# A change to a kernel

A Trainium2 kernel in raw Bass. Each change is traced through the code before it is run; then its result is given, and at the end why.

## The inputs

From the reference program:

~~~python
kernel_name = 'mk_xattn_ffn_d1_seqx_r4_61f9c6'
~~~

The reference program's inputs, by name, type and shape:

~~~text
x: float32 [4, 1024, 256]
ctx_1024: float32 [4, 77, 256]
L0_xattn_Wq: float32 [256, 256]
L0_xattn_bq: float32 [256]
L0_xattn_Wk: float32 [256, 256]
L0_xattn_bk: float32 [256]
L0_xattn_Wv: float32 [256, 256]
L0_xattn_bv: float32 [256]
L0_xattn_Wo: float32 [256, 256]
L0_xattn_bo: float32 [256]
L0_ffn_w_fc: float32 [1024, 256]
L0_ffn_b_fc: float32 [1024]
L0_ffn_w_proj: float32 [256, 1024]
L0_ffn_b_proj: float32 [256]
~~~

## The kernel

This version passes the check below. Parts that the changes do not touch are left out, as marked.

~~~python
from contextlib import ExitStack
import concourse.bass as bass
from concourse import mybir
ALU = mybir.AluOpType
ACT = mybir.ActivationFunctionType
AX = mybir.AxisListType
F32 = mybir.dt.float32
BF16 = mybir.dt.bfloat16
I32 = mybir.dt.int32
P = 128
T = 512
S = T // P
# ... lines 13 to 19 left out
        self.i, self.off = i, off
# ... lines 21 to 29 left out
    def at(self, d):
        return Tile(self.i, self.off + d)
# ... lines 32 to 34 left out
        self.b2, self.b1, self.a1, self.a2 = n >= 2, n >= 1, n < last, n < last - 1
tile = Tile
def wait(eng, sem, value):
    if isinstance(value, int) and value <= 0:
        return
    eng.wait_ge(sem, value)
def wait_apart(eng, sem, value, passed):
    wait(eng, sem, value)
    if not isinstance(value, int):
        eng.sem_inc(passed, 1)
# ... lines 45 to 47 left out
def add_magic(v, mag):
    vb, mb = by_block(v, mag)
    return vb, vb, mb, ALU.add
def sub_magic(v, mag, dst):
    vb, mb = by_block(v, mag)
    return dst.rearrange("p (b k) -> p b k", k=32), vb, mb, ALU.subtract
def xattn_ffn(nc, x, ctx_in, Wq, bq, Wk, bk, Wv, bv, Wo, bo, w_fc, b_fc, w_proj, b_proj, out):
    B, SEQ, D = x.shape
    KEYS = ctx_in.shape[1]
    H, DH = 16, 16
    HID = w_fc.shape[0]
    KC = D // P
    G = 2
    PAIRS = H // 2
    MAIN = 64
    SLOT = 16
    KP = MAIN + SLOT
    REST = KEYS - MAIN
    MC = HID // P
    NT = B * SEQ // T
    NB = D // 32
    assert (D, H * DH, T * 2, KC, MC) == (256, D, SEQ, 2, 8) and 0 < REST <= SLOT
    x_t = x.rearrange("b s d -> (b s) d").rearrange("(t p s) d -> t p s d", p=P, s=S)
    out_t = out.rearrange("b s d -> (b s) d").rearrange("(t p s) d -> t p s d", p=P, s=S)
    ctx_rows = ctx_in.rearrange("b k d -> (b k) d")
    CR = B * KEYS
    CONSTS = 11
    es = ExitStack()
    with es:
        def sb(name, shape, dt=F32):
            return es.enter_context(nc.sbuf_tensor(name, shape, dt))
        def sem(name):
            return es.enter_context(nc.semaphore(name))
        ident = sb("ident", [P, P])
# ... lines 82 to 85 left out
        b_qk = sb("b_qk", [P, 2, G])
# ... lines 87 to 89 left out
        head_mask = sb("head_mask", [P, 8], BF16)
        kblk = sb("kblk", [P, B, G, 4, 2 * KEYS], BF16)
        k_all = sb("k_all", [98, B, PAIRS, 2 * KP], BF16)
        k_rest = sb("k_rest", [98, PAIRS, 2 * SLOT], BF16)
        move = sb("move", [P, 4, 5 * 32], BF16)
        v_main = sb("v_main", [P, B, D])
        v_rest = sb("v_rest", [P, B, D])
        v_st = sb("v_st", [P, G, 2 * P])
        pair_head = sb("pair_head", [P, 2])
        parity = sb("parity", [P, 2])
        one_main = sb("one_main", [P, 2 * DH])
        one_rest = sb("one_rest", [P, P])
        one_row = sb("one_row", [1, P])
        bv_row = sb("bv_row", [1, D])
        stage_b = sb("stage_b", [P, MC * D + 2 * HID])
        wf_nat, wp_nat = stage_b[:, 0:MC * D], stage_b[:, MC * D:]
        hq = stage_b[:, :].bitcast(BF16).rearrange("p (u m n) -> p u m n", u=2, n=T)
        stage_c = sb("stage_c", [P, 4 * 2 * D])
        w_nat = stage_c[:, :].rearrange("p (w o d) -> p w o d", w=4, o=2)
        wf_q = stage_c[:, :].bitcast(BF16)[:, 0:MC * D]
        wp_q = stage_c[:, :].bitcast(BF16)[:, MC * D:]
        wf_mag = sb("wf_mag", [P, MC * D // 32])
        wfT = sb("wfT", [P, KC, MC, P], BF16)
        wpT = sb("wpT", [P, MC, D], BF16)
        neg_wsum = sb("neg_wsum", [P, D], BF16)
        x_in = sb("x_in", [P, 2, S, D])
        x_bo = sb("x_bo", [P, 2, S, D])
        stats1 = sb("stats1", [P, S, 6])
        mv1 = sb("mv1", [P, S, 2])
        rstd1 = sb("rstd1", [P, S])
        bias1 = sb("bias1", [P, S])
        stage_a = sb("stage_a", [P, 2 * MC * T])
        stack = stage_a[:, 0:PAIRS * T].bitcast(BF16).rearrange("p (u j n) -> p u j n", u=2, n=T)
# ... lines 123 to 137 stand in the diff
        q_lo = sb("q_lo", [P, G, T], BF16)
        neg_max = sb("neg_max", [P, S, H], BF16)
        maxT = sb("maxT", [H, T], BF16)
# ... lines 141 to 146 stand in the diff
        bias2 = sb("bias2", [P, S])
        xn2 = sb("xn2", [P, S * D])
        mag2 = sb("mag2", [P, S * NB])
        xq = sb("xq", [P, S * D], BF16)
        xqT = sb("xqT", [P, KC, NT * T], BF16)
# ... lines 152 to 156 left out
        ps = es.enter_context(nc.psum_tensor("ps", [P, 8, 512], F32))
        ps_bf = ps[:, :, :].rearrange("p b n -> p (b n)").bitcast(BF16).rearrange("p (b n) -> p b n", b=8)
        s_w = [sem(f"{n}_loaded") for n in ("wk", "wv", "wq", "wo")]
        s_ctx, s_bqk, s_bv, s_bias, s_wf, s_wp = (sem(f"{n}_loaded") for n in ("ctx", "bias_qk", "bias_v", "bias", "wf", "wp"))
        s_x = [sem(f"x_loaded{u}") for u in range(2)]
        s_qst = [sem(f"q_stacked{u}") for u in range(2)]
        s_mst = [sem(f"max_stacked{u}") for u in range(2)]
        s_vst = [sem(f"v_placed{g}") for g in range(G)]
        s_out = [sem(f"out_stored{u}") for u in range(2)]
        s_past_act = sem("waits_past_act")
        s_past_dve, s_past_sp = sem("waits_past_dve"), sem("waits_past_sp")
        s_eye = sem("eye_made")
        s_const = sem("constants_made")
        s_one = sem("ones_made")
        s_tw = sem("w_transposed")
        s_tc = sem("ctx_transposed")
        s_cw = sem("wT_copied")
        s_cc = sem("ctxT_copied")
        s_sel = sem("max_rows_made")
        s_mv = sem("move_made")
        s_cv = sem("ctx_for_v_ready")
# ... lines 178 to 180 left out
        s_k = sem("k_done")
        s_v = sem("v_done")
        s_khi = sem("k_hi_ready")
        s_klo = sem("k_lo_ready")
        s_kblk = sem("kblk_ready")
        s_vn = sem("v_nat_ready")
        s_wq = sem("weights_quantised")
        s_wqs = sem("weight_quant_step")
# ... lines 189 to 199 left out
        s_qlo = sem("q_lo_ready")
# ... lines 201 to 226 left out
        s_mb = sem("mag_hid_ready")
        s_addp = sem("hq_by_pool_ready")
        s_addd = sem("hq_by_dve_ready")
        s_f2 = sem("ffn2_done")
# ... lines 231 to 236 stand in the diff
        def load_x(act, t):
            wait_apart(act, s_xn1, t.n - 1, s_past_act)
            wait_apart(act, s_xb, t.n - 1, s_past_act)
            act.dma_start(x_in[:, t.u, :, :], x_t[t.n, :, :, :]).then_inc(s_x[t.u], 16)
        def load_v(sp, b, g):
            for n, v in enumerate((v_main, v_rest)):
                sp.dma_start(v_st[:, g, n * P:(n + 1) * P], v[:, b, g * P:(g + 1) * P]).then_inc(s_vst[g], 16)
        def stack_q(sp, t):
            wait_apart(sp, s_sa, 10 * (t.n - 1), s_past_sp)
            for r, (q, ready) in enumerate(((q_hi, s_qhi), (q_lo, s_qlo), (q_hi, s_qhi))):
                if r < 2:
                    wait_apart(sp, ready, 2 * t.n + 2, s_past_sp)
                for jj in range(4):
                    sp.dma_start(stack[32 * r:32 * r + 32, t.u, jj:PAIRS:4, :],
                                 q[32 * jj:32 * jj + 32, :, :]).then_inc(s_qst[t.u], 16)
        def stack_max(sp, t):
            wait_apart(sp, s_mTc, t.n + 1, s_past_sp)
            sp.dma_start(stack[96:98, t.u, :, :], maxT[:, :]).then_inc(s_mst[t.u], 16)
        QDMA, MDMA = 12 * 16, 16
        def sp_step(sp, t):
            near = Near(t, NT - 1)
            if near.a1:
                stack_q(sp, t.at(1))
            if near.a1 and t.u == 1:
                wait_apart(sp, s_pv, 10 * t.n + 5, s_past_sp)
                load_v(sp, t.pair + 1, 0)
            if near.a1:
                stack_max(sp, t.at(1))
            if near.a1 and t.u == 1:
                wait_apart(sp, s_pv, 10 * t.n + 10, s_past_sp)
# ... lines 267 to 288 left out
        def pe_ffn2(pe, t, s):
# ... lines 290 to 295 left out
            dst = ps[:, 6 + s // 2, (s % 2) * D:(s % 2) * D + D]
# ... lines 297 to 301 left out
        def pe_step2(pe, t):
# ... lines 303 to 313 left out
            if not near.b1:
                wait(pe, s_xqTc, NT)
            if near.a1:
                pe_magic(pe, t.at(1))
        def phase2_tensor(pe):
            t, last = Tile(0, 0), Tile(0, NT - 1)
            pe.wait_ge(s_exp, 10 * NT)
            pe.wait_ge(s_wc, 2)
            pe_ffn1(pe, t, 0, 2)
            pe.wait_ge(s_att, 2 * NT)
            pe_ffn1(pe, t, 2, 4)
            pe.wait_ge(s_x1, NT - 1)
# ... lines 326 to 333 left out
            pe.wait_ge(s_xqTc, NT - 1)
            pe_magic(pe, t)
            pe.wait_ge(s_x1, NT)
# ... lines 337 to 340 left out
        def act_gelu(act, t, lo, hi):
            for m in range(lo, hi):
# ... lines 343 to 347 left out
                nc.scalar.activation(hid[:, t.u, m, :], ps[:, m % 4, :], ACT.Gelu, bias=b_hid[:, m:m + 1]).then_inc(s_gelu, 1)
        def act_pow(act, t):
            wait(act, s_pt, 3 * t.n + 3)
            wait(act, s_mr, t.n)
            nc.scalar.activation(pow_all[:, :, :].rearrange("p s (b q) -> p s b q", q=4),
                                 pow_tok[:, :].rearrange("p (s b) -> p s b", s=S).unsqueeze(3).to_broadcast([P, S, 32, 4]), ACT.Copy).then_inc(s_pa, 1)
        def act_mag(act, t):
            wait(act, s_mr, t.n + 1)
            wait(act, s_f2, t.n - 1)
            nc.scalar.activation(mag_hid[:, t.u, :], ps[:, 5, :], ACT.Copy).then_inc(s_mb, 1)
# ... lines 358 to 369 left out
        def phase2_scalar(act):
# ... lines 371 to 373 left out
            act.wait_ge(s_pv, 10 * NT)
# ... lines 375 to 398 left out
        def quantise_hid(eng, engine, t, lo, hi, done):
            wait(eng, s_mb, t.n + 1)
            wait(eng, s_f2, t.n - 1)
            engine.tensor_tensor(hq[:, t.u, lo:hi, :], hid[:, t.u, lo:hi, :],
                                 mag_hid[:, t.u, :].unsqueeze(1).to_broadcast([P, hi - lo, T]), ALU.add).then_inc(done, 1)
        def dve_y(dve, t):
# ... lines 405 to 407 left out
            nc.vector.tensor_tensor(y[:, t.u, :, :].rearrange("p s d -> p (s d)"),
                                    ps[:, 6:8, :].rearrange("p b n -> p (b n)"),
                                    x1[:, bass.ds(t.n * (S * D), S * D)], ALU.add).then_inc(s_y, 1)
# ... lines 411 to 435 left out
        def pool_x1b(pool, t):
            nc.gpsimd.tensor_tensor(x1[:, bass.ds(t.n * (S * D), S * D)].rearrange("p (s d) -> p s d", d=D),
                                    x1[:, bass.ds(t.n * (S * D), S * D)].rearrange("p (s d) -> p s d", d=D),
                                    bp_all[:, :].unsqueeze(1).to_broadcast([P, S, D]), ALU.add).then_inc(s_x1b, 1)
        def pool_step2(pool, t):
            for lo, hi in BY_POOL if Near(t, NT - 1).a1 else LAST_BY_POOL:
                quantise_hid(pool, nc.gpsimd, t, lo, hi, s_addp)
            if not Near(t, NT - 1).b2:
                pool_x1b(pool, Tile(0, NT - 2 + t.off))
        def phase2_sync(sp):
            with sp.Fori(0, NT // 2) as i:
                for off in range(2):
                    t = tile(i, off)
                    wait_apart(sp, s_y, t.n + 1, s_past_sp)
                    sp.dma_start(out_t[t.n, :, :, :], y[:, t.u, :, :]).then_inc(s_out[t.u], 16)
            for u in range(2):
                sp.wait_ge(s_out[u], 16 * (NT // 2 + 1))
        def steps(eng, step):
            step(eng, Tile(0, 0))
            step(eng, Tile(0, 1))
            with eng.Fori(0, NT // 2 - 2) as i:
                step(eng, Tile(i, 2))
                step(eng, Tile(i, 3))
            step(eng, Tile(0, NT - 2))
            step(eng, Tile(0, NT - 1))
# ... lines 461 to 472 stand in the diff
                    sp.dma_start(b_qk[:, n, g:g + 1], b[g * P:(g + 1) * P].rearrange("(p o) -> p o", o=1)).then_inc(s_bqk, 16)
            load_w(1, Wv)
            sp.dma_start(bv_row[:, :], bv.rearrange("(o d) -> o d", o=1)).then_inc(s_bv, 16)
            sp.dma_start(x_in[:, 1, :, :], x_t[1, :, :, :]).then_inc(s_x[1], 16)
            load_w(3, Wo)
            sp.dma_start(bo_all[:, :], bo.partition_broadcast(P)).then_inc(s_bias, 16)
            sp.dma_start(wf_nat[:, :], w_fc.rearrange("(p m) d -> p (m d)", m=MC)).then_inc(s_wf, 16)
            sp.dma_start(wp_nat[:, :].rearrange("p (o n) -> p o n", o=2),
                         w_proj.rearrange("(o p) n -> p o n", p=P)).then_inc(s_wp, 16)
            sp.dma_start(bp_all[:, :], b_proj.partition_broadcast(P)).then_inc(s_bias, 16)
            sp.dma_start(b_hid[:, :], b_fc.rearrange("(p m) -> p m", m=MC)).then_inc(s_bias, 16)
            for u in range(2):
# ... lines 485 to 491 stand in the diff
            wait(pool, step, 3 * t.n + 3)
            wait(pool, s_xn1 if mv is mv1 else s_xn2, t.n)
            nc.gpsimd.tensor_tensor(dst[:, :], mv[:, :, 1], neg_half[:, :], ALU.pow).then_inc(done, 1)
            wait(pool, done, 2 * t.n + 1)
            nc.gpsimd.tensor_tensor(bias[:, :], mv[:, :, 0], dst[:, :], ALU.mult).then_inc(done, 1)
        def add_bo(pool, t):
            wait(pool, s_x[t.u], 16 * (t.pair + 1))
            wait(pool, s_x1, t.n - 1)
            nc.gpsimd.tensor_tensor(x_bo[:, t.u, :, :], x_in[:, t.u, :, :],
                                    bo_all[:, :].unsqueeze(1).to_broadcast([P, S, D]), ALU.add).then_inc(s_xb, 1)
        def pool_xq(pool, t):
            wait(pool, s_qt2, 5 * t.n + 4)
# ... lines 504 to 509 stand in the diff
                rstd(pool, t.at(2), mv1, rstd1, bias1, s_ln1, s_rs1)
            if near.b2:
                pool_xq(pool, t.at(-2))
# ... lines 513 to 518 stand in the diff
        def _(pool):
            g = nc.gpsimd
            g.memset(ident[:, :], 0.0).then_inc(s_eye, 1)
            g.memset(ident_bf[:, :], 0.0).then_inc(s_eye, 1)
            g.memset(magic_eye[:, :], 0.0).then_inc(s_eye, 1)
            g.memset(neg_half[:, :], -0.5).then_inc(s_const, 1)
            for n, (m, v) in enumerate(((ident, 1.0), (ident_bf, 1.0), (magic_eye, MAGIC_BF))):
# ... lines 526 to 528 left out
            g.memset(head_mask[:, :], 1.0).then_inc(s_const, 1)
            g.memset(one_rest[:, :], 1.0).then_inc(s_const, 1)
            pool.wait_ge(s_const, 3)
            g.affine_select(out=head_mask[:, :], in_=head_mask[:, :], compare_op=ALU.is_ge, fill=0.0, base=0,
                            pattern=[[-DH, 8]], channel_multiplier=1).then_inc(s_const, 1)
            rest = one_rest[:, :].rearrange("p (j c) -> p j c", c=2 * DH)
# ... lines 535 to 537 left out
            g.affine_select(out=head_mask[:, :], in_=head_mask[:, :], compare_op=ALU.is_ge, fill=0.0, base=DH - 1,
                            pattern=[[DH, 8]], channel_multiplier=-1).then_inc(s_const, 1)
            g.affine_select(out=rest, in_=rest, compare_op=ALU.is_ge, fill=0.0, base=2 * REST - 1,
                            pattern=[[2 * SLOT, 4], [0, 2 * DH]], channel_multiplier=-1).then_inc(s_const, 1)
            g.memset(move[:, :, :], 0.0).then_inc(s_const, 1)
            g.memset(ctx_rest[:, :, :, :], 0.0).then_inc(s_const, 1)
# ... lines 544 to 546 left out
            g.memset(k_all[:, :, :, 2 * KEYS:].rearrange("p b j k -> p (b j) k"), 0.0).then_inc(s_const, 1)
            pool.wait_ge(s_const, CONSTS)
            rstd(pool, first, mv1, rstd1, bias1, s_ln1, s_rs1)
            rstd(pool, first.next, mv1, rstd1, bias1, s_ln1, s_rs1)
            pool.wait_ge(s_bias, 16 * 3)
            add_bo(pool, first)
            steps(pool, pool_step)
            last = Tile(0, NT - 1)
# ... lines 555 to 558 left out
        def pe_xT(pe, t):
            wait(pe, s_xn1, t.n + 1)
            wait(pe, s_qlo, 2 * t.n)
            wait(pe, s_x1, t.n - 2)
            for k in range(KC):
                for s in range(S):
                    i = nc.tensor.transpose(ps[:, MI + k, s * P:(s + 1) * P], xn1[:, s, k * P:(k + 1) * P], ident[:, :])
                i.then_inc(s_xT, 1)
        def pe_q(pe, t, g, k):
            wait(pe, s_xTc, 2 * t.n + 2)
            i = nc.tensor.matmul(ps[:, MI + g, :], wT[:, 2, k, g * P:(g + 1) * P], xnT[:, k, :],
                                 start=(k == 0), stop=(k == KC - 1))
            if k == KC - 1:
                i.then_inc(s_q, 1)
        def pe_q_but_last(pe, t):
            for g, k in ((0, 0), (0, 1), (1, 0)):
                pe_q(pe, t, g, k)
        def pe_max_scores(pe, t, n):
# ... lines 577 to 583 stand in the diff
                wait(pe, s_xqTc, t.n - 3)
            nc.tensor.matmul(ps[:, SB0 + f, 0:4 * KEYS], q_hi[:, g, s * P:(s + 1) * P],
                             kblk[:, t.pair, g, 2 * f:2 * f + 2, 0:2 * KEYS], start=True, stop=True).then_inc(s_sb, 1)
        def pe_maxT(pe, t):
# ... lines 588 to 591 left out
        def pe_scores(pe, t, n):
# ... lines 593 to 598 left out
            if j == 0:
                for jj in range(4):
                    i = nc.tensor.matmul(ps[32 * jj:32 * jj + 32, SA0 + n % 2, :], k_rest[:, 4 * g + jj, :],
                                         stack[0:98, t.u, 4 * g + jj, :], start=True, stop=True)
            else:
                i = nc.tensor.matmul(ps[:, SA0 + n % 2, :], k_all[0:98, t.pair, 4 * g + j - 1, 0:2 * MAIN],
                                     stack[0:98, t.u, 4 * g + j - 1, :], start=True, stop=True)
            i.then_inc(s_sa, 1)
        def pe_pv(pe, t, n, ones):
            g, j = n // 5, n % 5
            if j == 0:
                if not ones:
# ... lines 611 to 623 left out
        def pe_wo(pe, t, s, q_read=0):
            if s == 0:
                wait(pe, s_att, 2 * t.n + 2)
                wait(pe, s_qlo, q_read)
# ... lines 628 to 633 left out
        def pe_xqT(pe, t, mx_read):
            wait(pe, s_xq, t.n + 1)
            wait(pe, s_mx, mx_read)
            for k in range(KC):
                for s in range(S):
                    i = nc.tensor.transpose(ps_bf[:, SB0 + 1, k * T + s * P:k * T + (s + 1) * P],
                                            xq[:, s * D + k * P:s * D + (k + 1) * P], ident_bf[:, :])
            i.then_inc(s_xqT, 1)
        def pe_ffn_weights(pe, n):
            pe.wait_ge(s_wq, n + 1)
            pe.wait_ge(s_mTc, NT)
            pe.wait_ge(s_xqTc, NT - 3 + n)
            for f in range(2):
                if n:
                    pe.wait_ge(s_wc, 2)
                for m in range(8):
                    if n == 0:
                        src = wf_q.rearrange("p (m d) -> p m d", m=MC)[:, m, f * P:(f + 1) * P]
                    else:
                        src = wp_q.rearrange("p (o r m) -> p o m r", o=2, m=MC)[:, m % 2, 4 * f + m // 2, :]
                    i = nc.tensor.transpose(ps_bf[:, SB0 + f, m * P:(m + 1) * P], src, ident_bf[:, :])
                i.then_inc(s_wt, 1)
        def pe_step(pe, t):
            near = Near(t, NT - 1)
# ... lines 658 to 660 left out
            def max_units(*units):
                if near.a1:
                    for unit in units:
                        pe_max_scores(pe, t.at(1), unit)
            def products(n, between=()):
                pe_pv(pe, t, n, 0)
# ... lines 667 to 672 stand in the diff
            if not near.a1:
                pe_ffn_weights(pe, 0)
            products(0)
# ... lines 676 to 684 left out
            products(4)
            scores(6)
            max_units(4, 5)
# ... lines 688 to 694 stand in the diff
            scores(7)
            products(5)
            max_units(8, 9)
# ... lines 698 to 703 stand in the diff
            scores(9)
            products(7)
            products(8)
            if near.a1:
                pe_maxT(pe, t.at(1))
            products(9)
            if near.b2:
                pe_xqT(pe, t.at(-2), 16 * (t.n + 2) if near.a1 else 16 * NT)
            if not near.a1:
                pe_ffn_weights(pe, 1)
            if near.a2:
                pe_q_but_last(pe, t.at(2))
        def pe_wT(pe, n, bank, read):
            pe.wait_ge(s_w[n], 16)
            wait(pe, s_cw, read)
            for k in range(KC):
                for o in range(2):
                    i = nc.tensor.transpose(ps[:, bank, (2 * k + o) * P:(2 * k + o + 1) * P],
                                            w_nat[:, n, o, k * P:(k + 1) * P], ident[:, :])
            i.then_inc(s_tw, 1)
        def pe_move_k(pe, j):
            g, jj = j // 4, j % 4
            wait(pe, s_kall, 2 * (j - 1))
# ... lines 727 to 735 stand in the diff
            i.then_inc(s_v, 1)
        @block.tensor
        def _(pe):
            pe.wait_ge(s_eye, 6)
            pe.wait_ge(s_ctx, 32)
            for k in range(KC):
                for c in range(3):
                    r = min(P, CR - c * P)
# ... lines 744 to 749 stand in the diff
                for k in range(KC):
# ... lines 751 to 786 stand in the diff
            wait(act, s_q, 2 * t.n)
            wait(act, s_xT, 2 * t.n + k + 1)
            nc.scalar.activation(xnT[:, k, :], ps[:, MI + k, :], ACT.Copy).then_inc(s_xTc, 1)
        def act_qhi(act, t, g):
            wait(act, s_q, 2 * t.n + g + 1)
            if g == 0:
                wait(act, s_sb, 16 * t.n)
                prev_stacked(act, t)
            nc.scalar.activation(q_hi[:, g, :], ps[:, MI + g, :], ACT.Identity,
                                 bias=b_qk[:, 0, g:g + 1]).then_inc(s_qhi, 1)
        def prev_stacked(eng, t):
            if isinstance(t.n, int) and t.n == 0:
# ... lines 799 to 801 left out
        def act_maxT(act, t):
            wait(act, s_mT, t.n + 1)
            if not (isinstance(t.n, int) and t.n == 0):
                wait(act, s_mst[1 - t.u], MDMA * (t.pair + t.u))
            nc.scalar.activation(maxT[:, :], ps_bf[0:H, SB0, 0:T], ACT.Copy).then_inc(s_mTc, 1)
        def act_exp(act, t, n):
            wait(act, s_sa, 10 * t.n + n + 1)
            wait(act, s_pv, 10 * t.n + n - 4)
            nc.scalar.activation(prob[:, n % 5, :], ps[:, SA0 + n % 2, :], ACT.Exp, scale=DH ** -0.5).then_inc(s_exp, 1)
        def act_rsum(act, t, g):
            wait(act, s_pv, 10 * t.n + 5 * (g + 1))
            wait(act, s_rsum, 2 * t.n + g)
            nc.scalar.activation(ln_sum[:, :], ps[:, PVV + 1, :], ACT.Ln).then_inc(s_ln, 1)
# ... lines 815 to 817 left out
        def act_xqT(act, t):
            wait(act, s_xqT, t.n + 1)
            nc.scalar.activation(xqT[:, :, bass.ds(t.n * T, T)], ps_bf[:, SB0 + 1, :].rearrange("p (k n) -> p k n", k=KC),
                                 ACT.Copy).then_inc(s_xqTc, 1)
        def act_xn1(act, t, s):
            if s == 0:
                wait(act, s_rs1, 2 * t.n + 2)
                wait(act, s_xT, 2 * t.n)
            i = nc.scalar.activation(xn1[:, s, :], x_in[:, t.u, s, :], ACT.Identity, bias=bias1[:, s:s + 1],
                                     scale=rstd1[:, s:s + 1])
            if s == S - 1:
                i.then_inc(s_xn1, 1)
        def act_xn2(act, t, s):
# ... lines 831 to 833 left out
            i = nc.scalar.activation(xn2[:, s * D:(s + 1) * D], x1[:, bass.ds(t.n * (S * D) + s * D, D)], ACT.Identity,
                                     bias=bias2[:, s:s + 1], scale=rstd2[:, s:s + 1])
            if s == S - 1:
# ... lines 837 to 842 stand in the diff
                dst = wpT[:, 4 * f:4 * (f + 1), :] if n else wfT[:, f, :, :]
                nc.scalar.activation(dst.rearrange("p a b -> p (a b)"), ps_bf[:, SB0 + f, :], ACT.Copy).then_inc(s_wc, 1)
        def act_step(act, t):
            near = Near(t, NT - 1)
# ... lines 847 to 850 left out
            if near.a1:
                act_qhi(act, t.at(1), 0)
                act_qhi(act, t.at(1), 1)
            if near.b2:
                act_xn2(act, t.at(-2), 0)
            if not near.a1:
# ... lines 857 to 862 stand in the diff
                    act_rsum(act, t, 0)
                    if near.a1 and t.u == 1:
                        act_k_rest(act, t.pair + 1)
                    if near.a2:
                        for s in range(S):
                            act_xn1(act, t.at(2), s)
                if near.a2 and n == 8:
                    for k in range(KC):
                        act_xT(act, t.at(2), k)
            if near.a1:
                act_maxT(act, t.at(1))
            act_rsum(act, t, 1)
            if near.b2:
                act_xqT(act, t.at(-2))
            if not near.a1:
                act_ffn_weights(act, 1)
# ... lines 879 to 888 stand in the diff
                act.wait_ge(s_tc, k + 1)
                nc.scalar.activation(ctxT[:, k, :], ps[:, 4 + k, 0:CR], ACT.Copy).then_inc(s_cc, 1)
            def act_wT(n, made):
                act.wait_ge(s_tw, made)
# ... lines 893 to 927 stand in the diff
                for i in range(2):
                    nc.scalar.activation(k_all[0:96, :, j, i:2 * KEYS:2],
# ... lines 930 to 938 stand in the diff
        def dve_stats(dve, t, src, st, mv, step):
            wait_apart(dve, s_rs1 if mv is mv1 else s_rs2, 2 * t.n, s_past_dve)
            for s in range(S):
                i = nc.vector.bn_stats(st[:, s, :], src(s))
# ... lines 943 to 948 left out
            nc.vector.tensor_scalar(mv[:, :, 0], mv[:, :, 0], -1.0, None, ALU.mult)
            nc.vector.tensor_scalar(mv[:, :, 1], mv[:, :, 1], EPS, None, ALU.add).then_inc(step, 1)
        def dve_ln1_stats(dve, t):
            wait(dve, s_x[t.u], 16 * (t.pair + 1))
            dve_stats(dve, t, lambda s: x_in[:, t.u, s, :], stats1, mv1, s_ln1)
        def dve_x1(dve, t):
            wait(dve, s_wo, t.n + 1)
            wait(dve, s_xb, t.n + 1)
            nc.vector.tensor_tensor(x1[:, bass.ds(t.n * (S * D), S * D)],
                                    ps[:, MI:MI + 2, :].rearrange("p b n -> p (b n)"),
                                    x_bo[:, t.u, :, :].rearrange("p s d -> p (s d)"), ALU.add).then_inc(s_x1, 1)
        def dve_ln2_stats(dve, t):
            wait_apart(dve, s_x1, t.n + 1, s_past_dve)
            dve_stats(dve, t, lambda s: x1[:, bass.ds(t.n * (S * D) + s * D, D)], stats2, mv2, s_ln2)
# ... lines 963 to 966 left out
        def magic(dve, v, mag, step, base):
            nc.vector.tensor_reduce(mag, v.rearrange("p (b k) -> p b k", k=32), AX.X, ALU.max,
                                    apply_absolute_value=True).then_inc(step, 1)
            wait(dve, step, base + 1)
            nc.vector.tensor_scalar(mag, mag, TINY, None, ALU.max).then_inc(step, 1)
            wait(dve, step, base + 2)
            nc.vector.tensor_scalar(mag.bitcast(I32), mag.bitcast(I32), EXP_MASK, None, ALU.bitwise_and).then_inc(step, 1)
            wait(dve, step, base + 3)
            nc.vector.tensor_scalar(mag, mag, MAGIC, None, ALU.mult).then_inc(step, 1)
        def dve_qlo(dve, t):
            for g in range(G):
# ... lines 978 to 980 left out
                nc.vector.scalar_tensor_tensor(q_lo[:, g, :], ps[:, MI + g, :], b_qk[:, 0, g:g + 1], q_hi[:, g, :],
                                               ALU.add, ALU.subtract).then_inc(s_qlo, 1)
        def dve_max(dve, t, n):
            s, g, f = n // 4, n // 2 % 2, n % 2
            wait(dve, s_sb, 16 * t.n + n + 1)
            if n == 0:
                wait(dve, s_mT, t.n)
            h = 8 * g + 4 * f
            nc.vector.tensor_reduce(neg_max[:, s, :].rearrange("p (i j) -> p j i", i=2)[:, h // 2:h // 2 + 2, :],
                                    ps[:, SB0 + f, 0:4 * KEYS].rearrange("p (j k i) -> p j i k", j=2, i=2),
                                    AX.X, ALU.max, negate=True).then_inc(s_mx, 1)
        def dve_attn(dve, t, g):
# ... lines 993 to 998 stand in the diff
                dve_qlo(dve, t.at(1))
                for m in range(4):
# ... lines 1001 to 1021 stand in the diff
                for m in range(8, 16):
                    dve_max(dve, t.at(1), m)
            if near.b1:
# ... lines 1025 to 1047 stand in the diff
            dve.wait_ge(s_one, 2)
            nc.vector.tensor_copy(one_main[:, :].rearrange("p (i d) -> p i d", i=2),
                                  parity[:, :].unsqueeze(2).to_broadcast([P, 2, DH])).then_inc(s_one, 1)
            rest = one_rest[:, :].rearrange("p (j i d) -> p j i d", i=2, d=DH)
            nc.vector.tensor_tensor(rest, rest, parity[:, :].unsqueeze(1).unsqueeze(3).to_broadcast([P, 4, 2, DH]),
                                    ALU.mult).then_inc(s_one, 1)
            eyes = ident_bf[:, :].rearrange("p (j c) -> p j c", j=4)
# ... lines 1055 to 1094 stand in the diff
        "L0_xattn_Wo", "L0_xattn_bo", "L0_ffn_w_fc", "L0_ffn_b_fc", "L0_ffn_w_proj", "L0_ffn_b_proj"]
def kernel(**inputs):
    import numpy as _np
    import concourse.bacc as _bacc
# ... lines 1099 to 1102 left out
    for name in _INS:
        a = _np.ascontiguousarray(inputs[name])
        arrays[f"in_{name}_dram"] = a
        args.append(nc.dram_tensor(f"in_{name}_dram", a.shape, _mybir.dt.from_np(a.dtype), kind="ExternalInput").ap())
# ... lines 1107 to 1110 left out
~~~

## The check

Each version is built for the chip and then run in the instruction-level simulator with its race detector on. The run must end, and the outputs must be finite and agree with the reference within bounds. A version can fail by a data race, a semaphore race, a deadlock, NaN or inf, wrong values, a read of memory that it has not written, or a refusal by the build. The simulator fills memory that was never written with NaN and refuses most reads of bytes that still belong to an earlier tile. The race detector takes semaphore waits and drains, with what follows from them, as order. Queue order serves between TensorE's matmuls and transposes, except in the row-tile case below; on another engine it does not order a compute instruction's write after an earlier compute instruction's read, whatever the distance. It also counts as data races, when nothing orders them, two engines on one PSUM bank and 32-partition quadrant, reads included; two matmuls from different row tiles of one tiling mode into one bank and quadrant; and two Pool instructions in which different Q7 cores both read or both write the same 16 partitions, the cores being counted from each operand's start partition. A wait on an engine's compute instruction covers its earlier compute instructions. Most reads of SBUF or PSUM bytes last written under another tensor's name are refused, padding included.

## Change 1, to the kernel above

~~~diff
--- before.py
+++ after.py
@@ -123,15 +123,6 @@
         prob = stage_a[:, 8 * T:13 * T].rearrange("p (k n) -> p k n", n=T)
         xn1 = stage_a[:, 13 * T:15 * T].rearrange("p (s d) -> p s d", d=D)
         ln_sum = stage_a[:, 15 * T:16 * T]
-        ctx_nat = stage_a[:, 8 * D:11 * D].rearrange("p (c d) -> p c d", d=D)
-        ctxT = stage_a[:, 11 * D:11 * D + KC * CR].rearrange("p (k n) -> p k n", k=KC)
-        o_kT = 11 * D + KC * CR
-        kT = stage_a[:, o_kT:o_kT + G * CR].bitcast(BF16).rearrange("p (a g n) -> p a g n", a=2, g=G)
-        kT_hi, kT_lo = kT[:, 0, :, :], kT[:, 1, :, :]
-        o_cv = o_kT + G * CR
-        ctx_main = stage_a[:, o_cv:o_cv + KC * B * P].rearrange("p (k b n) -> p k b n", k=KC, b=B)
-        ctx_rest = stage_a[:, o_cv + KC * B * P:o_cv + 2 * KC * B * P].rearrange("p (k b n) -> p k b n", k=KC, b=B)
-        assert o_cv + 2 * KC * B * P <= 13 * T
         hid = stage_a[:, :].rearrange("p (u m n) -> p u m n", u=2, n=T)
         xnT = sb("xnT", [P, KC, T])
         q_hi = sb("q_hi", [P, G, T], BF16)
@@ -141,6 +132,17 @@
         rsum = sb("rsum", [P, G, T])
         attnT = [sb("attnT", [P, G, T])[:, :, :], wT[:, 0:2, :, :].rearrange("p w k d -> p w (k d)")]
         x1 = sb("x1", [P, NT * S * D])
+        at = [NT // 2 * S * D]
+        def early(cols):
+            at[0] += cols
+            return x1[:, at[0] - cols:at[0]]
+        ctx_nat = early(3 * D).rearrange("p (c d) -> p c d", d=D)
+        ctxT = early(KC * CR).rearrange("p (k n) -> p k n", k=KC)
+        kT = early(G * CR).bitcast(BF16).rearrange("p (a g n) -> p a g n", a=2, g=G)
+        kT_hi, kT_lo = kT[:, 0, :, :], kT[:, 1, :, :]
+        ctx_main = early(KC * B * P).rearrange("p (k b n) -> p k b n", k=KC, b=B)
+        ctx_rest = early(KC * B * P).rearrange("p (k b n) -> p k b n", k=KC, b=B)
+        assert at[0] <= NT * S * D
         stats2 = sb("stats2", [P, S, 6])
         mv2 = sb("mv2", [P, S, 2])
         rstd2 = sb("rstd2", [P, S])
@@ -231,6 +233,7 @@
         s_x1b = sem("x1_bp_ready")
         s_y = sem("y_ready")
         SA0, PVV, SB0, MI = 0, 2, 4, 6
+        V_BANK = (PVV, MI, MI + 1, MI)
         BY_POOL, BY_DVE = ((0, 1), (1, 2), (2, 3), (3, 4), (6, 7), (7, 8)), ((4, 5), (5, 6))
         LAST_BY_POOL, LAST_BY_DVE = ((0, 2), (6, 7)), ((2, 4), (4, 6), (7, 8))
         first = Tile(0, 0)
@@ -461,12 +464,12 @@
         block = es.enter_context(nc.Block())
         @block.sync
         def _(sp):
+            def load_w(n, w):
+                sp.dma_start(w_nat[:, n, :, :], w.rearrange("(o p) d -> p o d", p=P)).then_inc(s_w[n], 16)
             sp.dma_start(ctx_nat[:, 0:2, :], ctx_rows[0:2 * P, :].rearrange("(c p) d -> p c d", p=P)).then_inc(s_ctx, 16)
             sp.dma_start(ctx_nat[0:CR - 2 * P, 2, :], ctx_rows[2 * P:CR, :]).then_inc(s_ctx, 16)
-            def load_w(n, w):
-                sp.dma_start(w_nat[:, n, :, :], w.rearrange("(o p) d -> p o d", p=P)).then_inc(s_w[n], 16)
+            sp.dma_start(x_in[:, 0, :, :], x_t[0, :, :, :]).then_inc(s_x[0], 16)
             load_w(0, Wk)
-            sp.dma_start(x_in[:, 0, :, :], x_t[0, :, :, :]).then_inc(s_x[0], 16)
             load_w(2, Wq)
             for n, b in enumerate((bq, bk)):
                 for g in range(G):
@@ -485,7 +488,6 @@
                 sp.sem_inc(s_out[u], 16)
             stack_q(sp, first)
             stack_max(sp, first)
-            wait_apart(sp, s_kblk, G * B, s_past_sp)
             steps(sp, sp_step)
             phase2_sync(sp)
         def rstd(pool, t, mv, dst, bias, step, done):
@@ -504,6 +506,13 @@
             nc.gpsimd.tensor_tensor(*add_magic(xn2[:, :], mag2[:, :])).then_inc(s_qt2, 1)
             wait(pool, s_qt2, 5 * t.n + 5)
             nc.gpsimd.tensor_tensor(*sub_magic(xn2[:, :], mag2[:, :], xq[:, :])).then_inc(s_xq, 1)
+        def quantise_weights(pool, n):
+            w, dst = ((wf_nat, wf_q), (wp_nat, wp_q))[n]
+            pool.wait_ge(s_tw, 4)
+            pool.wait_ge(s_wqs, 5 * n + 4)
+            nc.gpsimd.tensor_tensor(*add_magic(w, wf_mag[:, :])).then_inc(s_wqs, 1)
+            pool.wait_ge(s_wqs, 5 * n + 5)
+            nc.gpsimd.tensor_tensor(*sub_magic(w, wf_mag[:, :], dst)).then_inc(s_wq, 1)
         def pool_step(pool, t):
             near = Near(t, NT - 1)
             if near.a2:
@@ -513,6 +522,8 @@
                 pool_x1b(pool, t.at(-2))
             if near.a1:
                 add_bo(pool, t.at(1))
+            if not near.b2:
+                quantise_weights(pool, t.off)
             if near.b1:
                 rstd(pool, t.at(-1), mv2, rstd2, bias2, s_ln2, s_rs2)
         @block.gpsimd
@@ -577,7 +588,7 @@
             s, g, f = n // 4, n // 2 % 2, n % 2
             if n == 0:
                 wait(pe, s_qhi, 2 * t.n + 2)
-                wait(pe, s_kblk, G if isinstance(t.n, int) and t.n == 0 else G * B)
+                wait(pe, s_kblk, G * (t.n // 2 + 1) if isinstance(t.n, int) and t.n < 3 else G * B)
                 wait(pe, s_mTc, t.n)
             wait(pe, s_mx, 16 * t.n + n - 1)
             if n == 1:
@@ -667,6 +678,8 @@
                 max_units(*between)
                 pe_pv(pe, t, n, 1)
             scores(0, 1)
+            if not near.b2:
+                pe.wait_ge(s_sel, 1 + t.off)
             if near.a1:
                 pe_q(pe, t.at(1), 1, 1)
             scores(2)
@@ -688,7 +701,13 @@
             if near.b1:
                 for s in range(3):
                     pe_wo(pe, t.at(-1), s, 2 * t.n + (4 if near.a1 else 2))
+            if not near.b1:
+                wait(pe, s_qlo, 2 * t.n + 4)
+                pe_v(pe, 1)
+                pe_v(pe, 2)
             max_units(6)
+            if not near.b1:
+                pe_v(pe, 3)
             if near.b1:
                 pe_wo(pe, t.at(-1), 3)
             max_units(7)
@@ -698,6 +717,8 @@
             scores(8)
             products(6, (10, 11))
             max_units(12, 13)
+            if not near.b1:
+                pe.wait_ge(s_vn, 2 * B)
             if near.a2:
                 pe_xT(pe, t.at(2))
             max_units(14, 15)
@@ -727,9 +748,10 @@
             nc.tensor.matmul(ps[0:96, j % 2, 0:CR], move[:, jj, 0:96], kT_hi[:, g, :], start=True, stop=False)
             nc.tensor.matmul(ps[0:96, j % 2, 0:CR], move[:, jj, 64:160], kT_lo[:, g, :], start=False, stop=True).then_inc(s_k3, 1)
         def pe_v(pe, b):
-            wait(pe, s_vn, 2 * (b - 1))
+            wait(pe, s_cv, 4 * (b + 1))
+            wait(pe, s_vn, 2 * (b - 2))
             for n, c in enumerate((ctx_main, ctx_rest)):
-                dst = ps[:, 2 + b % 2, n * D:(n + 1) * D]
+                dst = ps[:, V_BANK[b], n * D:(n + 1) * D]
                 for k in range(KC):
                     nc.tensor.matmul(dst, c[:, k, b, :], wT[:, 1, k, :], start=(k == 0), stop=False)
                 i = nc.tensor.matmul(dst, one_row[:, :], bv_row[:, :], start=False, stop=True)
@@ -744,6 +766,7 @@
                     i = nc.tensor.transpose(ps[:, 4 + k, c * P:c * P + r], ctx_nat[0:r, c, k * P:(k + 1) * P], ident[0:r, 0:r])
                 i.then_inc(s_tc, 1)
             pe_wT(pe, 0, 0, 0)
+            pe_wT(pe, 2, 1, 0)
             pe.wait_ge(s_cc, 2)
             pe.wait_ge(s_cw, 1)
             for g in range(G):
@@ -751,36 +774,30 @@
                     i = nc.tensor.matmul(ps[:, 2 + g, 0:CR], wT[:, 0, k, g * P:(g + 1) * P], ctxT[:, k, :],
                                          start=(k == 0), stop=(k == KC - 1))
                 i.then_inc(s_k, 1)
-            pe_wT(pe, 2, 1, 0)
+                if g == 0:
+                    pe_xT(pe, first)
+            pe.wait_ge(s_cw, 2)
             pe_wT(pe, 1, 0, 1)
+            pe_q_but_last(pe, first)
+            pe_q(pe, first, 1, 1)
+            pe_wT(pe, 3, 1, 2)
+            pe.wait_ge(s_mv, 2)
+            pe.wait_ge(s_cw, 4)
             pe.wait_ge(s_klo, G)
             pe.wait_ge(s_bv, 16)
-            pe.wait_ge(s_cv, 2 * B)
             pe.wait_ge(s_const, CONSTS)
-            pe.wait_ge(s_cw, 3)
-            pe_v(pe, 0)
-            pe_xT(pe, first)
-            pe_v(pe, 1)
-            pe_wT(pe, 3, 1, 2)
-            pe_q_but_last(pe, first)
-            pe_q(pe, first, 1, 1)
-            pe_v(pe, 2)
-            pe.wait_ge(s_kblk, G)
-            pe.wait_ge(s_mv, 2)
-            pe.wait_ge(s_cw, 4)
             for n in range(16):
                 pe_max_scores(pe, first, n)
                 if n % 2 == 1:
                     pe_move_k(pe, n // 2)
-                if n == 3:
-                    pe_v(pe, 3)
-                if n == 8:
+                if n == 9:
                     pe_xT(pe, first.next)
             pe_maxT(pe, first)
             pe_q_but_last(pe, first.next)
-            pe.wait_ge(s_vn, 2 * B)
+            pe_v(pe, 0)
+            pe.wait_ge(s_vn, 2)
             pe.wait_ge(s_kall, 2 * PAIRS)
-            pe.wait_ge(s_sel, 2)
+            pe.wait_ge(s_sel, 1)
             steps(pe, pe_step)
             phase2_tensor(pe)
         def act_xT(act, t, k):
@@ -837,6 +854,19 @@
                 i.then_inc(s_xn2, 1)
         def act_k_rest(act, b):
             nc.scalar.activation(k_rest[:, :, :], k_all[:, b, :, 2 * MAIN:], ACT.Copy).then_inc(s_kr, 1)
+        def act_max_rows(b):
+            nc.scalar.activation(k_all[96:98, b:b + 2, :, 0:2 * KEYS].rearrange("p b j (k i) -> p (b j) k i", i=2),
+                                 ident[96:98, 96:98].unsqueeze(1).unsqueeze(1).to_broadcast([2, 2 * PAIRS, KEYS, 2]),
+                                 ACT.Copy).then_inc(s_sel, 1)
+        def act_ctx(b):
+            for k in range(KC):
+                rows = ctxT[:, k, b * KEYS:(b + 1) * KEYS]
+                nc.scalar.activation(ctx_main[:, k, b, :].rearrange("p (n i) -> p n i", i=2),
+                                     rows[:, 0:MAIN].unsqueeze(2).to_broadcast([P, MAIN, 2]), ACT.Copy).then_inc(s_cv, 1)
+                dst = ctx_rest[:, k, b, :].rearrange("p (j n i) -> p j n i", j=4, i=2)
+                nc.scalar.activation(dst[:, :, 0:REST, :],
+                                     rows[:, MAIN:].unsqueeze(1).unsqueeze(3).to_broadcast([P, 4, REST, 2]),
+                                     ACT.Copy).then_inc(s_cv, 1)
         def act_ffn_weights(act, n):
             for f in range(2):
                 act.wait_ge(s_wt, 2 * n + f + 1)
@@ -857,6 +887,10 @@
                 act_ffn_weights(act, 0)
             for n in range(2, 10):
                 act_exp(act, t, n)
+                if not near.b1 and 2 <= n < 5:
+                    act_ctx(n - 1)
+                if not near.b1 and n == 7:
+                    act_max_rows(2)
                 if near.b2 and 2 <= n < 5:
                     act_xn2(act, t.at(-2), n - 1)
                 if n == 5:
@@ -879,10 +913,6 @@
         @block.scalar
         def _(act):
             act.preload_act_table_set("natural_log_exp_and_others")
-            def act_max_rows(b):
-                nc.scalar.activation(k_all[96:98, b:b + 2, :, 0:2 * KEYS].rearrange("p b j (k i) -> p (b j) k i", i=2),
-                                     ident[96:98, 96:98].unsqueeze(1).unsqueeze(1).to_broadcast([2, 2 * PAIRS, KEYS, 2]),
-                                     ACT.Copy).then_inc(s_sel, 1)
             act.wait_ge(s_eye, 4)
             act_max_rows(0)
             for k in range(KC):
@@ -893,35 +923,29 @@
                 nc.scalar.activation(wT[:, n, :, :].rearrange("p k d -> p (k d)"), ps[:, (made - 1) % 2, :],
                                      ACT.Copy).then_inc(s_cw, 1)
             act_wT(0, 1)
+            act_wT(2, 2)
+            for s in range(S):
+                act_xn1(act, first, s)
+            act.wait_ge(s_bqk, 16 * 2 * G)
+            def act_khi(g):
+                act.wait_ge(s_k, g + 1)
+                nc.scalar.activation(kT_hi[:, g, :], ps[:, 2 + g, 0:CR], ACT.Identity, bias=b_qk[:, 1, g:g + 1]).then_inc(s_khi, 1)
+            act_khi(0)
+            for k in range(KC):
+                act_xT(act, first, k)
+            act_khi(1)
+            act_wT(1, 3)
+            for g in range(G):
+                act_qhi(act, first, g)
+            act_wT(3, 4)
             act.wait_ge(s_const, CONSTS)
             act.wait_ge(s_cc, 2)
-            for k in range(KC):
-                rows = ctxT[:, k, :].rearrange("p (b n) -> p b n", b=B)
-                nc.scalar.activation(ctx_main[:, k, :, :].rearrange("p b (n i) -> p b n i", i=2),
-                                     rows[:, :, 0:MAIN].unsqueeze(3).to_broadcast([P, B, MAIN, 2]), ACT.Copy)
-                for b in range(B):
-                    dst = ctx_rest[:, k, b, :].rearrange("p (j n i) -> p j n i", j=4, i=2)
-                    nc.scalar.activation(dst[:, :, 0:REST, :],
-                                         rows[:, b, MAIN:].unsqueeze(1).unsqueeze(3).to_broadcast([P, 4, REST, 2]),
-                                         ACT.Copy).then_inc(s_cv, 1)
-            act.wait_ge(s_bqk, 16 * 2 * G)
-            for g in range(G):
-                act.wait_ge(s_k, g + 1)
-                nc.scalar.activation(kT_hi[:, g, :], ps[:, 2 + g, 0:CR], ACT.Identity, bias=b_qk[:, 1, g:g + 1]).then_inc(s_khi, 1)
-            act_wT(2, 2)
-            act_wT(1, 3)
-            for s in range(S):
-                act_xn1(act, first, s)
-            for k in range(KC):
-                act_xT(act, first, k)
-            act_wT(3, 4)
-            for g in range(G):
-                act_qhi(act, first, g)
+            act_ctx(0)
             for s in range(S):
                 act_xn1(act, first.next, s)
             act.wait_ge(s_one, 2)
             for j in range(PAIRS):
-                if j == 4:
+                if j == 5:
                     for k in range(KC):
                         act_xT(act, first.next, k)
                 act.wait_ge(s_k3, j + 1)
@@ -930,9 +954,8 @@
                                          ps[0:96, j % 2, 0:CR].rearrange("p (b k) -> p b k", b=B),
                                          ACT.Copy, scale=pair_head[0:96, i:i + 1]).then_inc(s_kall, 1)
             act_maxT(act, first)
-            act_max_rows(2)
             wait(act, s_kall, 2 * PAIRS)
-            wait(act, s_sel, 2)
+            wait(act, s_sel, 1)
             act_k_rest(act, 0)
             steps(act, act_step)
             phase2_scalar(act)
@@ -993,6 +1016,21 @@
             wait(dve, s_rsum, 2 * t.n + g + 1)
             wait(dve, s_wo, t.n - 1)
             nc.vector.tensor_tensor(attnT[t.u][:, g, :], ps[:, PVV, :], rsum[:, g, :], ALU.mult).then_inc(s_att, 1)
+        def block_k(b):
+            for g in range(G):
+                mask = head_mask[:, :].rearrange("p (j i) -> p j i", i=2).unsqueeze(3).to_broadcast([P, 4, 2, KEYS])
+                src = kT_hi[:, g, b * KEYS:(b + 1) * KEYS].unsqueeze(1).unsqueeze(1).to_broadcast([P, 4, 2, KEYS])
+                dst = kblk[:, b, g, :, :].rearrange("p j (k i) -> p j i k", i=2)
+                nc.vector.tensor_tensor(dst, src, mask, ALU.mult).then_inc(s_kblk, 1)
+        def diagonal_v(dve, b):
+            dve.wait_ge(s_v, b + 1)
+            for n, ones in enumerate((one_main, one_rest)):
+                w = ones.shape[1]
+                dst = v_st[:, :, n * P:(n + 1) * P] if b == 0 else (v_main, v_rest)[n][:, b, :].rearrange("p (g c) -> p g c", g=G)
+                nc.vector.tensor_tensor(dst.rearrange("p g (r c) -> p g r c", c=w),
+                                        ps[:, V_BANK[b], n * D:(n + 1) * D].rearrange("p (g r c) -> p g r c", g=G, c=w),
+                                        ones[:, :].unsqueeze(1).unsqueeze(1).to_broadcast([P, G, P // w, w]),
+                                        ALU.mult).then_inc(s_vn, 1)
         def dve_step(dve, t):
             near = Near(t, NT - 1)
             if near.a1:
@@ -1001,21 +1039,23 @@
                     dve_max(dve, t.at(1), m)
             if near.a2:
                 dve_ln1_stats(dve, t.at(2))
-            if not near.a1:
-                for part in range(3):
-                    quantise_weights(dve, 1, part)
             dve_attn(dve, t, 0)
             if near.a1:
                 for m in range(4, 6):
                     dve_max(dve, t.at(1), m)
             if near.b2:
                 dve_amax2(dve, t.at(-2))
-            if near.a1:
-                for m in range(6, 8):
-                    dve_max(dve, t.at(1), m)
             if not near.b1:
-                quantise_weights(dve, 0, 0)
-                quantise_weights(dve, 0, 1)
+                diagonal_v(dve, 1)
+                diagonal_v(dve, 2)
+            if near.a1:
+                dve_max(dve, t.at(1), 6)
+            if not near.b1:
+                diagonal_v(dve, 3)
+            if near.a1:
+                dve_max(dve, t.at(1), 7)
+            if not near.b2:
+                block_k(t.off + 1)
             if near.b1:
                 dve_x1(dve, t.at(-1))
             if near.a1:
@@ -1025,23 +1065,16 @@
                 dve_ln2_stats(dve, t.at(-1))
             dve_attn(dve, t, 1)
             if not near.b1:
-                quantise_weights(dve, 0, 2)
-        def quantise_weights(dve, n, part):
-            w, dst, loaded = ((wf_nat, wf_q, s_wf), (wp_nat, wp_q, s_wp))[n]
-            if part == 0:
-                dve.wait_ge(loaded, 16)
-                dve.wait_ge(s_tw, 4)
-                if n:
-                    dve.wait_ge(s_wq, n)
-                magic(dve, w[:, :], wf_mag[:, :], s_wqs, 5 * n)
-            if part == 1:
-                wait(dve, s_wqs, 5 * n + 4)
-                nc.vector.tensor_tensor(*add_magic(w[:, :], wf_mag[:, :])).then_inc(s_wqs, 1)
-            if part == 2:
-                wait(dve, s_wqs, 5 * n + 5)
-                nc.vector.tensor_tensor(*sub_magic(w[:, :], wf_mag[:, :], dst[:, :])).then_inc(s_wq, 1)
+                weights_magic(dve, 1)
+            elif not near.b2:
+                block_k(3)
+        def weights_magic(dve, n):
+            dve.wait_ge((s_wf, s_wp)[n], 16)
+            wait(dve, s_wq, n)
+            magic(dve, (wf_nat, wp_nat)[n], wf_mag[:, :], s_wqs, 5 * n)
         @block.vector
         def _(dve):
+            dve_ln1_stats(dve, first)
             dve.wait_ge(s_const, CONSTS)
             nc.vector.tensor_reduce(parity[:, :], ident[:, :].rearrange("p (c i) -> p i c", i=2), AX.X, ALU.max).then_inc(s_one, 1)
             nc.vector.tensor_reduce(pair_head[:, :], head_mask[:, :].rearrange("p (j i) -> p i j", i=2), AX.X, ALU.max).then_inc(s_one, 1)
@@ -1055,40 +1088,19 @@
             nc.vector.tensor_copy(move[:, :, 0:64].rearrange("p j (r c) -> p j r c", r=2),
                                   eyes.unsqueeze(2).to_broadcast([P, 4, 2, 32])).then_inc(s_mv, 1)
             nc.vector.tensor_copy(move[:, :, 128:160], eyes).then_inc(s_mv, 1)
-            dve_ln1_stats(dve, first)
             dve.wait_ge(s_bqk, 16 * 2 * G)
             for g in range(G):
                 dve.wait_ge(s_khi, g + 1)
                 nc.vector.scalar_tensor_tensor(kT_lo[:, g, :], ps[:, 2 + g, 0:CR], b_qk[:, 1, g:g + 1], kT_hi[:, g, :],
                                                ALU.add, ALU.subtract).then_inc(s_klo, 1)
-            def block_k(b):
-                for g in range(G):
-                    mask = head_mask[:, :].rearrange("p (j i) -> p j i", i=2).unsqueeze(3).to_broadcast([P, 4, 2, KEYS])
-                    src = kT_hi[:, g, b * KEYS:(b + 1) * KEYS].unsqueeze(1).unsqueeze(1).to_broadcast([P, 4, 2, KEYS])
-                    dst = kblk[:, b, g, :, :].rearrange("p j (k i) -> p j i k", i=2)
-                    nc.vector.tensor_tensor(dst, src, mask, ALU.mult).then_inc(s_kblk, 1)
-            def diagonal_v(b):
-                dve.wait_ge(s_v, b + 1)
-                for n, ones in enumerate((one_main, one_rest)):
-                    w = ones.shape[1]
-                    shape = [P, G, P // w, w]
-                    dst = v_st[:, :, n * P:(n + 1) * P] if b == 0 else (v_main, v_rest)[n][:, b, :].rearrange("p (g c) -> p g c", g=G)
-                    nc.vector.tensor_tensor(dst.rearrange("p g (r c) -> p g r c", c=w),
-                                            ps[:, 2 + b % 2, n * D:(n + 1) * D].rearrange("p (g r c) -> p g r c", g=G, c=w),
-                                            ones[:, :].unsqueeze(1).unsqueeze(1).to_broadcast(shape), ALU.mult).then_inc(s_vn, 1)
             block_k(0)
             dve_ln1_stats(dve, first.next)
-            dve.wait_ge(s_one, 4)
-            diagonal_v(0)
-            diagonal_v(1)
             dve_qlo(dve, first)
-            diagonal_v(2)
             for n in range(16):
                 dve_max(dve, first, n)
-                if n == 5:
-                    diagonal_v(3)
-            for b in range(1, B):
-                block_k(b)
+            dve.wait_ge(s_one, 4)
+            diagonal_v(dve, 0)
+            weights_magic(dve, 0)
             steps(dve, dve_step)
             phase2_vector(dve)
 _INS = ["x", "ctx_1024", "L0_xattn_Wq", "L0_xattn_bq", "L0_xattn_Wk", "L0_xattn_bk", "L0_xattn_Wv", "L0_xattn_bv",
~~~

### Trace

1. Hunks in order.
- `ctx_nat`, `ctxT`, `kT`, `ctx_main` and `ctx_rest` move from `stage_a` to the upper half of `x1`.
- New `V_BANK = (PVV, MI, MI + 1, MI)`, that is banks (2, 6, 7, 6).
- SP: load order changes, and the `s_kblk` wait before `steps` goes.
- Pool: `quantise_weights` runs in steps 0 and 1.
- PE: new `s_kblk` count, an `s_sel` wait, `pe_v(1..3)` in step 0, an `s_vn` wait before `pe_xT`, a new count in `pe_v`, a reordered prologue.
- ACT: `act_ctx(b)` per batch, `act_max_rows(2)` in step 0, a reordered prologue.
- DVE: `diagonal_v` 1 to 3 in step 0, `block_k` 1 to 3 in steps 0 and 1, `weights_magic`, stats first.

2. Does the new home fit, and who overwrites it? T=512, S=4, D=256, SEQ=1024. `pe_v` for 3 and `V_BANK` of four entries give B=4, so NT=8. `x1` has 8192 columns and `early` starts at 4096. KEYS is at most 80, so CR is at most 320: 768 + 640 + 640 + 1024 + 1024 = 4096, which ends at 8192 at most. The first `dve_x1` into that half is tile 4, in step 5. By then `diagonal_v(3)` has waited for `s_v` at 4, which follows the PE reads of the context tiles and, through `s_cv`, the ACT reads of `ctxT`. `block_k(3)` in step 1 reads `kT_hi` on DVE itself; tile 4's `wait(dve, s_wo, ...)` follows PE work behind `s_kblk` at 8. Closed.

3. The removed SP wait kept `stack` writes off the old context bytes in `stage_a`. Those bytes no longer hold context, so nothing is left for it to protect.

4. Are the kblk counts right? Tile 1 has pair 0 and waits G*(0+1)=2, tile 2 waits 4, and later ones wait 8. DVE makes batch 1 in step 0 and batches 2 and 3 in step 1. Step 0 needs 2, from the prologue; step 1 needs 4, from step 0; step 2 needs 8, from step 1. No cycle.

5. Prologue, for deadlock. PE: `pe_wT` 0 and 2, K group 0, then `pe_xT(first)` waits `s_xn1` at 1. ACT copies wT 0 and 2, then normalises after Pool's rstd, which needs DVE's stats, now issued first. `act_khi(0)` needs `s_k` 1, given before `pe_xT`. The `act_xT` pair follows, then `act_khi(1)` with PE's group 1. `act_wT(1, 3)` reads bank 0, written after `s_cw` reaches 1; `pe_wT(3, 1, 2)` writes bank 1 after `s_cw` reaches 2. ACT then takes `act_qhi` and `act_wT(3, 4)`, and PE waits for `s_cw` 4. All proceed.

6. `pe_xT(first.next)` sits after move 4. It needs `s_xn1` 2, issued by ACT before the PAIRS loop, and `s_qlo` 2, issued by DVE before its maxima. ACT calls `act_xT` at j=5, having served moves 0 to 4. `pe_move_k(5)` needs `s_kall` 8, reached after j=3. No cycle, and banks 6 and 7 are free by `s_qlo`.

7. `act_ctx(b)` increments `s_cv` 2*KC=4 times. `pe_v(b)` waits 4(b+1): 4, 8, 12, 16. Batch 0 comes in the ACT prologue and batches 1 to 3 after exp 2, 3 and 4. The `ctx_rest` padding comes from Pool's memset, covered by `CONSTS`. Every operand is written before use.

8. Bank 2 for `pe_v(0)`: the K projection left data there that DVE read for `kT_lo`; `pe.wait_ge(s_klo, G)` covers it. Banks 6 and 7 for `pe_v(1)` and `pe_v(2)`: tile 1's q values were read up to `s_qlo` 4, and `wait(pe, s_qlo, 2 * t.n + 4)` gives exactly 4 at t=0. Closed.

9. Is bank 6 free for `pe_v(3)`? `V_BANK[1]` and `V_BANK[3]` are both 6. `diagonal_v` adds 2 to `s_vn` per batch: 2 after batch 0, 4 after batch 1. The wait is `wait(pe, s_vn, 2 * (b - 2))`, which for b=3 is 2. That value is already met in the prologue by batch 0, where PE itself has `pe.wait_ge(s_vn, 2)`. So this wait does not cover DVE's read of batch 1 in bank 6.

10. Does another wait cover it? Between `pe_v(2)` and `pe_v(3)` stands only `max_units(6)`. That is `pe_max_scores` for tile 1, n=6, with `wait(pe, s_mx, 16 * t.n + n - 1)` = 21. `s_mx` reaches 21 when tile 1's maximum 4 is done. DVE's order is maxima 4 and 5, then `dve_amax2` (not in step 0), `diagonal_v(1)`, `diagonal_v(2)`, and maximum 6. So 21 is met before `diagonal_v(1)` is issued. The waits on n=0 and n=1 do not apply to n=6. `s_cv` at 16 depends on ACT's exps, which do not need `diagonal_v(1)`.

11. `pe_v(3)` starts with a matmul at ps[:, 6, 0:256] on all partitions. DVE's two `tensor_tensor` reads take ps[:, 6, 0:512] for batch 1. DVE waits `s_v` at 2, which orders the batch 1 write before the read, but nothing orders the read before the batch 3 write. PE could even finish batch 3 first and give batch 1 the wrong V. The Trainium skill's PSUM page also makes a TensorE write beside a VectorE read in one bank and quadrant a collision.

12. Remaining places. `pe.wait_ge(s_vn, 2 * B)` comes after `pe_v(3)` and guards only `pe_xT` of tile 2. Pool's `quantise_weights(0)` waits `s_wqs` 4 from `weights_magic(0)`, and DVE's `weights_magic(1)` waits `s_wq` 1, so `wf_mag` is not overwritten early. `k_all` rows for batches 2 and 3 are covered by `s_sel` 2 in PE step 1.

13. The space, the prologue and the other counts hold. The unordered pair in bank 6 during step 0 is missing an edge on every schedule, so the race detector should report it before any wrong value is compared. Forecast: a data race between `pe_v(3)` and `diagonal_v(1)`.

Verdict before the run: it fails with a data race (chance of passing: 4 in 100).

### Result

The version failed with a data race.

~~~text
PsumBankConflict: PSUM bank conflict (core 0): DVE READ(ps) and the earlier PE WRITE(ps) both use PSUM bank 6, partitions 0-31, and nothing orders them: the earlier instruction is PE instruction #136 and engine DVE is only synchronized with PE instructions through #127.
Prior Instruction I-826 :  PE Matmult out=[dt.float32@ps_set+3072:[[4096, 128], [1, 256]]] in=[dt.float32@wT_set+768:[[2048, 128], [1, 256]], dt.float32@x1_set+6992:[[8192, 128], [1, 128]]] start_tensor_calc=False stop_tensor_calc=False tile_size=(128, 128) tile_position=(0, 0) 
Current Instruction I-3515 : DVE TensorTensor wait:S[v_done]>=2 out=[dt.float32@v_main_set+256:[[1024, 128], [1, 256]]] in=[dt.float32@ps_set+3072:[[4096, 128], [1, 256]], dt.float32@one_main_set:[[32, 128], [0, 2], [0, 4], [1, 32]]] op=AluOpType.mult  update:S[v_nat_ready]++1
~~~

## Trying a fix

Steps 9 to 11 found this fault: DVE I-3515, the batch 1 read in `diagonal_v` behind `v_done` 2, shares bank 6 with `pe_v(3)`'s matmul I-826. The repair makes `pe_v(3)` wait for `s_vn` 4.

~~~diff
--- before.py
+++ after.py
@@ -750,5 +750,5 @@
         def pe_v(pe, b):
             wait(pe, s_cv, 4 * (b + 1))
-            wait(pe, s_vn, 2 * (b - 2))
+            wait(pe, s_vn, 2 * (b - 1))
             for n, c in enumerate((ctx_main, ctx_rest)):
                 dst = ps[:, V_BANK[b], n * D:(n + 1) * D]
~~~

For b=3 the wait becomes 4, which both reads of batch 1 must reach before bank 6 is rewritten. For b=2 it is 2, already passed in the prologue; b=0 and b=1 still wait for nothing. A deadlock is the new risk, but `diagonal_v(1)` needs only `pe_v(1)` and maxima 4 and 5, whose scores PE issues earlier. A second fault hidden behind the first remains possible, in the reordered prologue or in left-out lines. Chance of passing: 90 in 100.

The patched version passed the check.

The run confirms that with `2 * (b - 1)` the check passes; the patched version was not run on a chip. The patch cures the fault and gives up the overlap of `pe_v(3)` with the batch 1 reads; b=2 gains no real wait.

The forecast's "needs only `pe_v(1)` and maxima 4 and 5" is false: DVE issues `dve_attn(dve, t, 0)` first. Its products precede `pe_v(1)` on PE, so no cycle follows.

## Why change 1 failed

The deciding rule is that a write to a reused PSUM bank and quadrant must be ordered after the last reader of that bank and quadrant on another engine, here by a wait for at least the count that this reader reaches. It comes from the message and from the Trainium skill's PSUM page, where a TensorE write beside a VectorE read in one bank and quadrant raises PSUM_COLLISION. A chip can therefore be harmed when they overlap, and a batch 3 write landing first would give batch 1 wrong values (not run). Before the change, banks `2 + b % 2` went with `2 * (b - 1)`.

The trace in hindsight. The forecast was right. Steps 9 and 10 decided it, and recounted, both hold. One phrase in step 12 is false: "guards only `pe_xT` of tile 2". The wait for 8 also precedes `pe_q_but_last(pe, t.at(2))`, which writes the MI banks too; the finding is unaffected. The patched version's pass settles for the simulator the doubts closed in steps 2 to 8, among them the context in `x1`, the kblk counts and the prologue order. No second fault showed.

To carry over. When a change re-maps PSUM banks through a table, recompute for each reuse the semaphore value that the previous reader of that bank reaches, and check that the writer's own wait, or another wait that it follows, covers at least that value. A value that an earlier batch already gave does not.
